# Output stores of the sync queue moved one slot later relative to the per-batch context and transposed-input loads

A Trainium2 kernel in raw Bass, reviewed for correctness before it was run.

## The reference

~~~python
import numpy as np
import jax
import jax.numpy as jnp
def _softmax(x, axis=-1):
    return jax.nn.softmax(x, axis=axis)
def _gelu(x):
    return jax.nn.gelu(x, approximate=True)
def _silu(x):
    return jax.nn.silu(x)
def _sigmoid(x):
    return jax.nn.sigmoid(x)
def _layernorm(x, axis=-1, eps=1e-05):
    m = jnp.mean(x, axis=axis, keepdims=True)
    v = jnp.var(x, axis=axis, keepdims=True)
    return (x - m) / jnp.sqrt(v + eps)
def _scatter_add(tgt, idx, src, axis=0):
    return tgt.at[idx].add(src)
def _segment_sum(src, seg, n):
    return jax.ops.segment_sum(src, seg, n)
kernel_name = 'mk_xattn_ffn_d1_seqx_r4_453614'
def setup_inputs(seed: int=0):
    np.random.seed(seed)
    _w = jnp.asarray
    def _rec_inputs():
        import jax
        import jax.numpy as jnp
        _rk = jax.random.key(seed)
        x = -0.000125 + 0.9999 * jax.random.normal(jax.random.fold_in(_rk, 1), (8, 512, 512), jnp.float32)
        _lenS = 512 - jax.random.randint(jax.random.fold_in(_rk, 7), (8,), 0, max(1, 512 // 4) + 1, jnp.int32)
        _lenS2 = 64 - jax.random.randint(jax.random.fold_in(_rk, 8), (8,), 0, max(1, 64 // 4) + 1, jnp.int32)
        _ctx_2048P = jax.random.normal(jax.random.fold_in(_rk, 11), (8, 16, 512), jnp.float32)
        _ctx_2048c = jax.random.dirichlet(jax.random.fold_in(_rk, 511), 0.3 * jnp.ones((16,), jnp.float32), (8, 64))
        _ctx_2048t = jnp.einsum('bsk,bkd->bsd', _ctx_2048c, _ctx_2048P)
        _ctx_2048t = _ctx_2048t * jax.lax.rsqrt(jnp.mean(jnp.square(_ctx_2048t)) + 1e-12) * 0.953939
        ctx_2048 = -0.000514642 + 1.00011 * (_ctx_2048t + 0.3 * jax.random.normal(jax.random.fold_in(_rk, 611), (8, 64, 512), jnp.float32))
        _validS = jnp.arange(512)[None, :] < _lenS[:, None]
        _validS2 = jnp.arange(64)[None, :] < _lenS2[:, None]
        _causal = jnp.tril(jnp.ones((512, 512), dtype=bool))
        mask_BxS2_bk0 = jnp.logical_not(jnp.broadcast_to(_validS2[:, :], (8, 64)))
        return (x, ctx_2048, mask_BxS2_bk0)
    x, ctx_2048, mask_BxS2_bk0 = _rec_inputs()
    def _L0_xattn_setup():
        import jax, jax.numpy as jnp
        import numpy as np
        key = jax.random.key(seed)
        k1, k2, k3 = jax.random.split(key, 3)
        B, S, D, M = (8, 512, 512, 128)
        hidden_states = jax.random.normal(k1, (B, S, D), dtype=jnp.float32)
        memory_tokens = jax.random.normal(k2, (B, M, D), dtype=jnp.float32)
        memory_mask = jax.random.randint(k3, (B, M), 0, 2).astype(jnp.bool_)
        return {'hidden_states': hidden_states, 'memory_tokens': memory_tokens, 'memory_mask': memory_mask}
    _L0_xattn_all = _L0_xattn_setup()
    _L0_xattn_in = {k: v for k, v in _L0_xattn_all.items() if k in ()}
    del _L0_xattn_all
    def _L0_ffn_setup():
        import jax, jax.numpy as jnp
        import numpy as np
        EPS = 1e-08
        def _rmsnorm(x, g):
            return g * (x * jax.lax.rsqrt(jnp.mean(x * x, axis=-1, keepdims=True) + EPS))
        def _act_quant(x):
            scale = 127.0 / jnp.clip(jnp.max(jnp.abs(x), axis=-1, keepdims=True), 0.0001, None)
            y = jnp.clip(jnp.round(x * scale), -128, 127) / scale
            return x + jax.lax.stop_gradient(y - x)
        def _ternary_quant(w):
            s = jnp.mean(jnp.abs(w))
            wq = jnp.round(jnp.tanh(w / (s + EPS))) * jnp.arctanh(s)
            return w + jax.lax.stop_gradient(wq - w)
        def _linear_bit(x, w, g):
            xq = _act_quant(_rmsnorm(x, g))
            wq = _ternary_quant(w)
            return jnp.einsum('bsd,od->bso', xq, wq)
        key = jax.random.key(seed)
        k = jax.random.split(key, 4)
        B, S, D, H = (4, 512, 512, 2048)
        std_up = float(np.sqrt(2.0 / (D + H)))
        std_dn = float(np.sqrt(2.0 / (H + D)))
        return {'x': jax.random.normal(k[0], (B, S, D), dtype=jnp.float32), 'w1': jax.random.normal(k[1], (H, D), dtype=jnp.float32) * std_up, 'g1': jnp.ones((D,), dtype=jnp.float32), 'w2': jax.random.normal(k[2], (H, D), dtype=jnp.float32) * std_up, 'g2': jnp.ones((D,), dtype=jnp.float32), 'w3': jax.random.normal(k[3], (D, H), dtype=jnp.float32) * std_dn, 'g3': jnp.ones((H,), dtype=jnp.float32)}
    _L0_ffn_all = _L0_ffn_setup()
    _L0_ffn_in = {k: v for k, v in _L0_ffn_all.items() if k in ('w1', 'g1', 'w2', 'g2', 'w3', 'g3')}
    del _L0_ffn_all
    return {'x': x, 'ctx_2048': ctx_2048, 'mask_BxS2_bk0': mask_BxS2_bk0, 'L0_ffn_w1': _L0_ffn_in['w1'], 'L0_ffn_g1': _L0_ffn_in['g1'], 'L0_ffn_w2': _L0_ffn_in['w2'], 'L0_ffn_g2': _L0_ffn_in['g2'], 'L0_ffn_w3': _L0_ffn_in['w3'], 'L0_ffn_g3': _L0_ffn_in['g3']}
def reference(x, ctx_2048, mask_BxS2_bk0, L0_ffn_w1, L0_ffn_g1, L0_ffn_w2, L0_ffn_g2, L0_ffn_w3, L0_ffn_g3):
    import jax
    import jax.numpy as jnp
    def _L0_xattn_ref(hidden_states, memory_tokens, memory_mask):
        import jax, jax.numpy as jnp
        import numpy as np
        B, S, D = hidden_states.shape
        scale = 1.0 / jnp.sqrt(jnp.asarray(D, hidden_states.dtype))
        scores = jnp.einsum('bsd,bmd->bsm', hidden_states, memory_tokens) * scale
        neg_inf = jnp.asarray(-1e+30, scores.dtype)
        scores = jnp.where(memory_mask[:, None, :], scores, neg_inf)
        attn = jax.nn.softmax(scores, axis=-1)
        readout = jnp.einsum('bsm,bmd->bsd', attn, memory_tokens)
        valid_b = jnp.any(memory_mask, axis=-1)
        out = jnp.where(valid_b[:, None, None], readout, jnp.zeros_like(readout))
        return out
    def _L0_ffn_ref(x, w1, g1, w2, g2, w3, g3):
        import jax, jax.numpy as jnp
        import numpy as np
        EPS = 1e-08
        def _rmsnorm(x, g):
            return g * (x * jax.lax.rsqrt(jnp.mean(x * x, axis=-1, keepdims=True) + EPS))
        def _act_quant(x):
            scale = 127.0 / jnp.clip(jnp.max(jnp.abs(x), axis=-1, keepdims=True), 0.0001, None)
            y = jnp.clip(jnp.round(x * scale), -128, 127) / scale
            return x + jax.lax.stop_gradient(y - x)
        def _ternary_quant(w):
            s = jnp.mean(jnp.abs(w))
            wq = jnp.round(jnp.tanh(w / (s + EPS))) * jnp.arctanh(s)
            return w + jax.lax.stop_gradient(wq - w)
        def _linear_bit(x, w, g):
            xq = _act_quant(_rmsnorm(x, g))
            wq = _ternary_quant(w)
            return jnp.einsum('bsd,od->bso', xq, wq)
        swish = jax.nn.silu(_linear_bit(x, w1, g1))
        x_v = _linear_bit(x, w2, g2)
        h = swish * x_v
        return _linear_bit(h, w3, g3)
    x = x + _L0_xattn_ref(_layernorm(x, axis=-1), ctx_2048, mask_BxS2_bk0)
    x = x + _L0_ffn_ref(_layernorm(x, axis=-1), L0_ffn_w1, L0_ffn_g1, L0_ffn_w2, L0_ffn_g2, L0_ffn_w3, L0_ffn_g3)
    return x
_drawn_inputs = setup_inputs
def setup_inputs(seed=0):
    import zlib
    import numpy as np
    out = dict(_drawn_inputs(seed))
    spreads = {'L0_ffn_g1': (1.0, 0.2), 'L0_ffn_g2': (1.0, 0.2), 'L0_ffn_g3': (1.0, 0.2)}
    factors = {}
    for name, (base, spread) in spreads.items():
        noise = np.random.default_rng([zlib.crc32(name.encode()), seed]).standard_normal(out[name].shape)
        drawn = base * np.exp(spread * noise) if base else spread * noise
        out[name] = jnp.asarray(drawn.astype(out[name].dtype))
    for name, factor in factors.items():
        out[name] = (out[name] * factor).astype(out[name].dtype)
    return out
~~~

## The kernel before

This version deadlocked:

~~~text
DeadlockException: Deadlock detected!
simulate(): machine quiescent with 6 timeline(s) still parked — deadlock:
  core 0 I-112: parked on SemWait { wait: SyncWait { sync_type: semaphore, id: 189, ant_name: Some("x2_made"), wait_mode: sem_ge_imm, wait_value: Some(3), wait_reg: None }, receive_overhead_ns: 0 }
  core 0 I-1172: parked on SemWait { wait: SyncWait { sync_type: semaphore, id: 169, ant_name: Some("up1_ps"), wait_mode: sem_ge_reg, wait_value: None, wait_reg: Some("Activation_tmp_1169") }, receive_overhead_ns: 4 }
  core 0 I-2135: parked on SemWait { wait: SyncWait { sync_type: semaphore, id: 111, ant_name: Some("ctxc_in"), wait_mode: sem_ge_reg, wait_value: None, wait_reg: Some("DVE_tmp_2132") }, receive_overhead_ns: 7 }
  core 0 I-2137: parked on DeviceAcquire { device: Engine { engine: DVE, component: WAIT_STAGE }, role: OTHER, parts: DeviceParts { mask: 65535, mode: 0 } }
  core 0 I-4835: parked on SemWait { wait: SyncWait { sync_type: semaphore, id: 172, ant_name: Some("hp_made"), wait_mode: sem_ge_reg, wait_value: None, wait_reg: Some("Pool_tmp_481") }, receive_overhead_ns: 8 }
  core 0 I-4873: parked on SemWait { wait: SyncWait { sync_type: semaphore, id: 135, ant_name: Some("cc_made"), wait_mode: sem_ge_reg, wait_value: None, wait_reg: Some("PE_tmp_3609") }, receive_overhead_ns: 12 }
  Core 0: DVE waits for SP, SP waits for DVE.
  The program has branches, so an instruction said to be still to come may never run.
[cut]
~~~

~~~python
from contextlib import ExitStack
import concourse.bass as bass
from concourse import mybir
ALU = mybir.AluOpType
ACT = mybir.ActivationFunctionType
AX_X = mybir.AxisListType.X
F32 = mybir.dt.float32
BF16 = mybir.dt.bfloat16
I16 = mybir.dt.int16
U8 = mybir.dt.uint8
P = 128
NEG = 1e30
LN_EPS = 1e-5
RMS_EPS = 1e-8
ACT_MAX_FLOOR = 1e-4
QMAX = 127.0
MAGIC = 1.5 * 2.0 ** 23
CODE = 0x4000
def bit_ffn_xattn(nc, x, xT, ctx_rows, mask, maskT, w1T, w2T, w3T, g1, g2, g3, out):
    B, S, D = x.shape
    M = ctx_rows.shape[1]
    H = g3.shape[0]
    KD = D // P
    KH = H // P
    TPB = S // P
    NT = B * TPB
    NCH = 4
    CH = H // NCH
    HB = 8
    HALF = HB * P
    NHALF = H // HALF
    LEAD = 2
    WC = 4
    WN = D * H // P // WC
    SPLIT = B // 2
    assert CH == 512 and KD * 2 == HB and TPB == 4 and 2 * M == P and D == 512
    with ExitStack() as ctx:
        def sb(name, shape, dt=F32):
            return ctx.enter_context(nc.sbuf_tensor(name, shape, dt))
        def ps(name, shape, dt=F32):
            return ctx.enter_context(nc.psum_tensor(name, shape, dt))
        def sem(name):
            return ctx.enter_context(nc.semaphore(name))
        X = sb("X", [P, NT * D])
        stageA = X[:, SPLIT * TPB * D:]
        stageB = sb("stageB", [P, KD * H])
        W1q = sb("W1q", [P, KD, H], BF16)
        W2q = sb("W2q", [P, KD, H], BF16)
        W3q = sb("W3q", [P, KH, D], BF16)
        xTs = sb("xTs", [P, KD, TPB, P])
        g12b = sb("g12b", [P, 2, D])
        g3b = sb("g3b", [P, H])
        ctxc = sb("ctxc", [M, D])
        ctxr = sb("ctxr", [P, D])
        cstat = sb("cstat", [M, 6])
        cmean = sb("cmean", [M, 2])
        cc = sb("cc", [M, D])
        ccT = sb("ccT", [P, KD, M])
        mask8 = sb("mask8", [P, B * M], U8)
        mask8T = sb("mask8T", [M, B], U8)
        mbias = sb("mbias", [P, B, M])
        maskf = sb("maskf", [P, B, M])
        mcol = sb("mcol", [M, B])
        valid = sb("valid", [P, B])
        xstat = sb("xstat", [P, TPB, 6])
        xmv = sb("xmv", [P, TPB, 2])
        xve = sb("xve", [P, TPB])
        xrs = sb("xrs", [P, TPB])
        rs = sb("rs", [P, TPB])
        sm = sb("sm", [P, TPB, M])
        smax = sb("smax", [P, TPB])
        nbias = sb("nbias", [P, TPB])
        prob = sb("prob", [P, TPB, M])
        psum_p = sb("psum_p", [P, TPB])
        rinv = sb("rinv", [P, TPB])
        rval = sb("rval", [P, TPB])
        probT = sb("probT", [P, TPB // 2, P])
        mhalf = sb("mhalf", [P, TPB])
        ones = sb("ones", [P, P])
        identf = sb("identf", [P, P])
        identb = sb("identb", [P, P], BF16)
        wabs = sb("wabs", [P, 3, WC])
        wsum = sb("wsum", [P, 3])
        ws = sb("ws", [P, 3])
        wse = sb("wse", [P, 3])
        winv = sb("winv", [P, 3])
        junk = sb("junk", [P, H], BF16)
        at = [sb(f"at{i}", [P, 3]) for i in range(8)]
        wc = sb("wc", [P, 3])
        astat = sb("astat", [P, 6])
        amv = sb("amv", [P, 2])
        avk = sb("avk", [P, 1])
        ak = sb("ak", [P, 1])
        xc = sb("xc", [P, D])
        ga = sb("ga", [P, 2, D])
        am = sb("am", [P, 2])
        aa = sb("aa", [P, 2])
        ar = sb("ar", [P, 2])
        af = sb("af", [P, 2])
        NZ = 4
        asc = [sb(f"asc{i}", [P, 2]) for i in range(NZ)]
        asq = [sb(f"asq{i}", [P, 1]) for i in range(NZ)]
        v12 = sb("v12", [P, 2, D])
        q12T = [sb(f"q12T{i}", [P, HB, P], BF16) for i in range(2)]
        sg = [sb(f"sg{i}", [P, CH]) for i in range(2)]
        hp, gh, v3 = (stageB[:, i * H:(i + 1) * H] for i in range(3))
        q3T = sb("q3T", [P, KH, P], BF16)
        hss = sb("hss", [P, NHALF])
        hm = sb("hm", [P, NCH])
        hs1 = sb("hs1", [P, 1])
        hm1 = sb("hm1", [P, 1])
        hve = sb("hve", [P, 1])
        hk = sb("hk", [P, 1])
        hkk = sb("hkk", [P, 1])
        ha = sb("ha", [P, 1])
        hr = sb("hr", [P, 1])
        hf = sb("hf", [P, 1])
        hsc = [sb(f"hsc{i}", [P, 1]) for i in range(2)]
        S1 = [ps(f"S1_{i}", [P, CH]) for i in range(2)]
        S2 = [ps(f"S2_{i}", [P, CH]) for i in range(2)]
        T = ps("T", [P, HB, P], BF16)
        DN = ps("DN", [P, D])
        R = [ps(f"R{i}", [P, D]) for i in range(2)]
        Tint = T[:].bitcast(I16)
        names = """const_zero const_ones const_mhalf ident_zero ident_f ident_b mask_in mask_f mask_ready valid_ready gains_in
            ctxc_in ctxr_in xT_in x_in
            w1_abs w2_abs w3_abs w_tot w_totred w_mean w_eps w_inv w1_tanh w2_tanh w3_tanh w1_q w2_q w3_q
            coef_step coef_ratio coef_ln coef_ready
            cc_stat cc_mean cc_made ccT_ps ccT_made x_stat x_mv x_ve x_rs rs_made
            scores_ps scores_made smax_made nbias_made prob_made rinv_made rval_made probT_ps probT_made
            ro_ps x1_made
            a_stat a_mv a_vk a_k a_xc a_ga a_am a_max a_r a_f a_sc a_sq v12_made t12_ps q12_made
            up1_ps up2_ps silu_made hp_made sq_made gh_made gh_max
            h_sum h_max h_ve h_k h_kk h_a h_r h_f h_sc v3_made t3_ps q3_made down_ps x2_made stored""".split()
        sems = {n: sem(n) for n in names}
        class Named:
            pass
        s = Named()
        s.__dict__.update(sems)
        w_in = [[sem(f"w{i + 1}_in_{k}") for k in range(WC)] for i in range(3)]
        def xtile(t):
            return X[:, bass.ds(t * D, D)]
        def lowhalf(v):
            return v.bitcast(BF16).rearrange("p (n two) -> p n two", two=2)[:, :, 0]
        block = ctx.enter_context(nc.Block())
        def batches(eng, slot):
            def four(b, **kw):
                for j in range(TPB):
                    slot(b, j, **kw)
            four(0, first=True, attn=True)
            with eng.Fori(1, B - LEAD) as b:
                four(b, attn=True)
            if LEAD > 1:
                with eng.Fori(B - LEAD, B - 1) as b:
                    four(b)
            four(B - 1, last=True)
        @block.sync
        def _(sp):
            def load_ctxc(a):
                if not (isinstance(a, int) and a == 0):
                    sp.wait_ge(s.cc_made, a)
                sp.dma_start(ctxc[:, :], ctx_rows[a]).then_inc(s.ctxc_in, 16)
            def load_ctxr(a):
                if not (isinstance(a, int) and a == 0):
                    sp.wait_ge(s.ro_ps, 2 * a)
                for h in range(2):
                    sp.dma_start(ctxr[h * M:(h + 1) * M, :], ctx_rows[a]).then_inc(s.ctxr_in, 16)
            def load_xT(a):
                if not (isinstance(a, int) and a == 0):
                    sp.wait_ge(s.scores_ps, a)
                sp.dma_start(xTs[:, :, :, :].rearrange("p k j q -> p (k j q)"), xT[a]).then_inc(s.xT_in, 16)
            def load_x(a):
                if not (isinstance(a, int) and a == 0):
                    sp.wait_ge(s.x_in, a * 16)
                dst = X[:, bass.ds(a * (TPB * D), TPB * D)]
                sp.dma_start(dst, x[a].rearrange("(p j) d -> p (j d)", p=P)).then_inc(s.x_in, 16)
            def load_w(dst, w, k, landed):
                sp.dma_start(dst[:, k * WN:(k + 1) * WN], w[:, k * WN:(k + 1) * WN]).then_inc(landed, 16)
            def store(b, j, t):
                sp.wait_ge(s.x2_made, t + 1)
                src = xtile(t)
                dst = out[b].rearrange("(p j) d -> p j d", p=P)[:, j, :]
                sp.dma_start(dst, src).then_inc(s.stored, 16)
            sp.dma_start(mask8[:, :], mask.partition_broadcast(P)).then_inc(s.mask_in, 16)
            sp.dma_start(mask8T[:, :], maskT).then_inc(s.mask_in, 16)
            load_ctxc(0)
            load_xT(0)
            load_x(0)
            load_ctxr(0)
            for k in range(WC):
                load_w(stageA, w1T, k, w_in[0][k])
            sp.dma_start(g12b[:, 0, :], g1.partition_broadcast(P)).then_inc(s.gains_in, 16)
            sp.dma_start(g12b[:, 1, :], g2.partition_broadcast(P)).then_inc(s.gains_in, 16)
            for k in range(WC):
                load_w(stageB[:, :], w2T, k, w_in[1][k])
            sp.dma_start(g3b[:, :], g3.partition_broadcast(P)).then_inc(s.gains_in, 16)
            for a in range(1, LEAD + 1):
                load_ctxc(a)
                load_xT(a)
                load_x(a)
                load_ctxr(a)
            for k in range(WC):
                sp.wait_ge(s.w1_q, k + 1)
                load_w(stageA, w3T, k, w_in[2][k])
            for a in range(LEAD + 1, SPLIT):
                load_x(a)
            sp.wait_ge(s.w3_q, WC)
            for a in range(SPLIT, B):
                load_x(a)
            def store_t(b, j):
                if j == 0:
                    store(b - 1, TPB - 1, b * TPB - 1)
                else:
                    store(b, j - 1, b * TPB + j - 1)
            def loads_for(b, a):
                load_ctxc(a)
                load_xT(a)
                load_ctxr(a)
            def four(b, first=False, loads=False):
                for j in range(TPB):
                    if not (first and j == 0):
                        store_t(b, j)
                    if loads and j == 3:
                        loads_for(b, b + LEAD + 1)
            four(0, first=True, loads=True)
            with sp.Fori(1, B - LEAD - 1) as b:
                four(b, loads=True)
            with sp.Fori(B - LEAD - 1, B) as b:
                four(b)
            store(B - 1, TPB - 1, NT - 1)
            sp.wait_ge(s.stored, 16 * NT)
        @block.gpsimd
        def _(pool):
            nc.gpsimd.memset(identf[:, :], 0.0).then_inc(s.ident_zero, 1)
            nc.gpsimd.memset(identb[:, :], 0.0).then_inc(s.ident_zero, 1)
            nc.gpsimd.memset(mhalf[:, :], -0.5).then_inc(s.const_mhalf, 1)
            pool.wait_ge(s.ident_zero, 2)
            for t, done in ((identf, s.ident_f), (identb, s.ident_b)):
                nc.gpsimd.affine_select(out=t[:, :], in_=t[:, :], compare_op=ALU.not_equal, fill=1.0, base=0,
                                        pattern=[[-1, P]], channel_multiplier=1).then_inc(done, 1)
            pool.wait_ge(s.const_mhalf, 1)
            def attention(a):
                pool.wait_ge(s.x_mv, a + 1)
                pool.nop(nofuse=True)
                nc.gpsimd.tensor_scalar(xve[:, :], xmv[:, :, 1], 1.0, LN_EPS, ALU.mult, ALU.add).then_inc(s.x_ve, 1)
                pool.wait_ge(s.x_ve, a + 1)
                nc.gpsimd.tensor_tensor(xrs[:, :], xve[:, :], mhalf[:, :], ALU.pow).then_inc(s.x_rs, 1)
                pool.wait_ge(s.x_rs, a + 1)
                pool.nop(nofuse=True)
                nc.gpsimd.tensor_scalar(rs[:, :], xrs[:, :], float(D) ** -0.5, 0.0, ALU.mult, ALU.add).then_inc(s.rs_made, 1)
            def stage_a(t):
                pool.wait_ge(s.a_mv, t + 1)
                pool.nop(nofuse=True)
                nc.gpsimd.tensor_scalar(avk[:, :], amv[:, 1:2], 1.0 + RMS_EPS, RMS_EPS * LN_EPS,
                                        ALU.mult, ALU.add).then_inc(s.a_vk, 1)
                pool.wait_ge(s.a_vk, t + 1)
                nc.gpsimd.tensor_tensor(ak[:, :], avk[:, :], mhalf[:, 0:1], ALU.pow).then_inc(s.a_k, 1)
            def round_12(t):
                pool.wait_ge(s.a_f, t + 1)
                if not (isinstance(t, int) and t == 0):
                    pool.wait_ge(s.t12_ps, t)
                for i in range(2):
                    pool.nop(nofuse=True)
                    nc.gpsimd.tensor_scalar(v12[:, i, :], ga[:, i, :], af[:, i:i + 1], MAGIC + CODE,
                                            ALU.mult, ALU.add).then_inc(s.v12_made, 1)
            def gain_3(t, n):
                pool.wait_ge(s.hp_made, NCH * t + n + 1)
                if not (isinstance(t, int) and t == 0):
                    pool.wait_ge(s.v3_made, NHALF * (t - 1) + n * NHALF // NCH + 1)
                part = slice(n * CH, (n + 1) * CH)
                nc.gpsimd.tensor_tensor(gh[:, part], hp[:, part], g3b[:, part], ALU.mult).then_inc(s.gh_made, 1)
            def stage_h(t, z):
                pool.wait_ge(s.h_sum, t + 1)
                pool.nop(nofuse=True)
                nc.gpsimd.tensor_scalar(hve[:, :], hs1[:, :], asq[z][:, :], RMS_EPS, ALU.mult, ALU.add).then_inc(s.h_ve, 1)
                pool.wait_ge(s.h_ve, t + 1)
                nc.gpsimd.tensor_tensor(hk[:, :], hve[:, :], mhalf[:, 0:1], ALU.pow).then_inc(s.h_k, 1)
            def round_3(t):
                pool.wait_ge(s.h_f, t + 1)
                for h in range(NHALF):
                    if not (isinstance(t, int) and t == 0):
                        pool.wait_ge(s.t3_ps, NHALF * (t - 1) + h + 1)
                    pool.nop(nofuse=True)
                    nc.gpsimd.tensor_scalar(v3[:, h * HALF:(h + 1) * HALF], gh[:, h * HALF:(h + 1) * HALF],
                                            hf[:, :], MAGIC + CODE, ALU.mult, ALU.add).then_inc(s.v3_made, 1)
            for a in range(LEAD):
                attention(a)
            for t in range(2):
                stage_a(t)
                round_12(t)
            def slot(b, j, first=False, last=False, attn=False):
                t = b * TPB + j
                ahead = not (last and j >= TPB - 2)
                gain_3(t, 0)
                if ahead:
                    stage_a(t + 2)
                gain_3(t, 1)
                if ahead:
                    round_12(t + 2)
                if attn and j == 0:
                    attention(b + LEAD)
                gain_3(t, 2)
                gain_3(t, 3)
                stage_h(t, j % NZ)
                round_3(t)
            batches(pool, slot)
        @block.scalar
        def _(act):
            def attention_ccT(a):
                act.wait_ge(s.ccT_ps, a + 1)
                if not (isinstance(a, int) and a == 0):
                    act.wait_ge(s.scores_ps, a)
                nc.scalar.copy(ccT[:, :, :].rearrange("p k m -> p (k m)"), R[0][:, 0:KD * M]).then_inc(s.ccT_made, 1)
            def attention_exp(a):
                act.wait_ge(s.nbias_made, a + 1)
                if not (isinstance(a, int) and a == 0):
                    act.wait_ge(s.probT_ps, a)
                for j in range(TPB):
                    nc.scalar.activation(prob[:, j, :], sm[:, j, :], ACT.Exp, bias=nbias[:, j:j + 1],
                                         scale=rs[:, j:j + 1], accum_out=psum_p[:, j:j + 1]).then_inc(s.prob_made, 1)
            def attention_probT(a):
                act.wait_ge(s.probT_ps, a + 1)
                nc.scalar.copy(probT[:, :, :].rearrange("p i q -> p (i q)"), R[0][:, 0:TPB // 2 * P])\
                    .then_inc(s.probT_made, 1)
            def evac_12(t, q):
                act.wait_ge(s.t12_ps, t + 1)
                nc.scalar.activation(q12T[q][:, :, :].rearrange("p k q -> p (k q)"), Tint.rearrange("p k q -> p (k q)"),
                                     ACT.Copy, bias=-float(CODE)).then_inc(s.q12_made, 1)
            def evac_3(t, h):
                act.wait_ge(s.t3_ps, NHALF * t + h + 1)
                if not (isinstance(t, int) and t == 0):
                    act.wait_ge(s.down_ps, t)
                nc.scalar.activation(q3T[:, h * HB:(h + 1) * HB, :].rearrange("p k q -> p (k q)"),
                                     Tint.rearrange("p k q -> p (k q)"), ACT.Copy, bias=-float(CODE)).then_inc(s.q3_made, 1)
            def silu(t, n, z):
                act.wait_ge(s.up1_ps, NCH * t + n + 1)
                if not (isinstance(t, int) and NCH * t + n < 2):
                    act.wait_ge(s.hp_made, NCH * t + n - 1)
                nc.scalar.activation(sg[n % 2][:, :], S1[n % 2][:, :], ACT.Silu, scale=asc[z][:, 0:1])\
                    .then_inc(s.silu_made, 1)
            def square(t, h):
                act.wait_ge(s.hp_made, NCH * t + (h + 1) * NCH // NHALF)
                if not (isinstance(t, int) and t == 0):
                    act.wait_ge(s.h_sum, t)
                nc.scalar.activation(junk[:, h * HALF:(h + 1) * HALF], hp[:, h * HALF:(h + 1) * HALF], ACT.Square,
                                     accum_out=hss[:, h:h + 1]).then_inc(s.sq_made, 1)
            def weight_tanh(i, src, k, inv, done):
                chunk = src[:, k * WN:(k + 1) * WN]
                nc.scalar.activation(chunk, chunk, ACT.Tanh, scale=winv[:, i:i + 1]).then_inc(done, 1)
            def weight_abs(i, src, k, landed, done):
                unused = (W1q, W2q, W3q)[i][:, :, :].rearrange("p k n -> p (k n)")
                act.wait_ge(landed, 16)
                nc.scalar.activation(unused[:, k * WN:(k + 1) * WN], src[:, k * WN:(k + 1) * WN], ACT.Abs,
                                     accum_out=wabs[:, i, k:k + 1]).then_inc(done, 1)
            attention_ccT(0)
            attention_exp(0)
            attention_probT(0)
            for k in range(WC):
                weight_abs(0, stageA, k, w_in[0][k], s.w1_abs)
            act.wait_ge(s.w_inv, 1)
            for k in range(WC):
                weight_tanh(0, stageA, k, winv, s.w1_tanh)
            for k in range(WC):
                weight_abs(1, stageB[:, :], k, w_in[1][k], s.w2_abs)
            act.wait_ge(s.w_inv, 2)
            for k in range(WC):
                weight_tanh(1, stageB[:, :], k, winv, s.w2_tanh)
            for a in range(1, LEAD):
                attention_ccT(a)
                attention_exp(a)
                attention_probT(a)
            act.wait_ge(s.coef_ratio, 1)
            nc.scalar.activation(at[6][:, 0:2], at[5][:, 0:2], ACT.Ln).then_inc(s.coef_ln, 1)
            evac_12(0, 0)
            for k in range(WC):
                weight_abs(2, stageA, k, w_in[2][k], s.w3_abs)
            act.wait_ge(s.w_inv, 3)
            for k in range(WC):
                weight_tanh(2, stageA, k, winv, s.w3_tanh)
            act.wait_ge(s.coef_ratio, 2)
            nc.scalar.activation(at[6][:, 2:3], at[5][:, 2:3], ACT.Ln).then_inc(s.coef_ln, 1)
            def slot(b, j, first=False, last=False, attn=False):
                t = b * TPB + j
                old = not (first and j == 0)
                silu(t, 0, j % NZ)
                if old:
                    evac_3(t - 1, 0)
                silu(t, 1, j % NZ)
                square(t, 0)
                if attn and j == 0:
                    attention_ccT(b + LEAD)
                if attn and j == 1:
                    attention_exp(b + LEAD)
                if attn and j == 2:
                    attention_probT(b + LEAD)
                if old:
                    evac_3(t - 1, 1)
                silu(t, 2, j % NZ)
                if not (last and j == TPB - 1):
                    evac_12(t + 1, (j + 1) % 2)
                silu(t, 3, j % NZ)
                square(t, 1)
            batches(act, slot)
            for h in range(NHALF):
                evac_3(NT - 1, h)
        @block.vector
        def _(dve):
            nc.vector.memset(ones[:, :], 1.0).then_inc(s.const_ones, 1)
            dve.wait_ge(s.mask_in, 32)
            nc.vector.tensor_scalar(mbias[:, :, :].rearrange("p b m -> p (b m)"), mask8[:, :], NEG, -NEG,
                                    ALU.mult, ALU.add).then_inc(s.mask_ready, 1)
            nc.vector.tensor_copy(mcol[:, :], mask8T[:, :]).then_inc(s.mask_ready, 1)
            nc.vector.tensor_copy(maskf[:, :, :].rearrange("p b m -> p (b m)"), mask8[:, :]).then_inc(s.mask_f, 1)
            dve.wait_ge(s.mask_f, 1)
            nc.vector.tensor_reduce(valid[:, :], maskf[:, :, :], AX_X, ALU.max).then_inc(s.valid_ready, 1)
            dve.wait_ge(s.mask_ready, 2)
            def attention_cc(a):
                dve.wait_ge(s.ctxc_in, 16 * (a + 1))
                nc.vector.bn_stats(cstat[:, :], ctxc[:, :]).then_inc(s.cc_stat, 1)
                dve.wait_ge(s.cc_stat, a + 1)
                dve.nop(nofuse=True)
                nc.vector.bn_aggr(cmean[:, :], cstat[:, :]).then_inc(s.cc_mean, 1)
                dve.wait_ge(s.cc_mean, a + 1)
                if not (isinstance(a, int) and a == 0):
                    dve.wait_ge(s.ccT_ps, a)
                nc.vector.tensor_scalar(cc[:, :], ctxc[:, :], cmean[:, 0:1], mcol[:, bass.ds(a, 1)],
                                        ALU.subtract, ALU.mult).then_inc(s.cc_made, 1)
            def attention_xstat(a):
                dve.wait_ge(s.x_in, 16 * (a + 1))
                for j in range(TPB):
                    nc.vector.bn_stats(xstat[:, j, :], xtile(a * TPB + j)).then_inc(s.x_stat, 1)
                dve.wait_ge(s.x_stat, TPB * (a + 1))
                for j in range(TPB):
                    if j == 0:
                        dve.nop(nofuse=True)
                    ins = nc.vector.bn_aggr(xmv[:, j, :], xstat[:, j, :])
                ins.then_inc(s.x_mv, 1)
            def attention_softmax(a):
                dve.wait_ge(s.scores_ps, a + 1)
                bias = mbias[:, bass.ds(a, 1), :].broadcast_to([P, TPB, M])
                nc.vector.tensor_tensor(sm[:, :, :], R[1][:, 0:TPB * M].rearrange("p (j m) -> p j m", j=TPB), bias,
                                        ALU.add).then_inc(s.scores_made, 1)
                dve.wait_ge(s.scores_made, a + 1)
                nc.vector.tensor_reduce(smax[:, :], sm[:, :, :], AX_X, ALU.max).then_inc(s.smax_made, 1)
                dve.wait_ge(s.smax_made, a + 1)
                dve.wait_ge(s.rs_made, a + 1)
                nc.vector.scalar_tensor_tensor(out=nbias[:, :], in0=smax[:, :], scalar=-1.0, in1=rs[:, :],
                                               op0=ALU.mult, op1=ALU.mult).then_inc(s.nbias_made, 1)
            def attention_norm(a):
                dve.wait_ge(s.prob_made, TPB * (a + 1))
                nc.vector.reciprocal(rinv[:, :], psum_p[:, :]).then_inc(s.rinv_made, 1)
                dve.wait_ge(s.rinv_made, a + 1)
                nc.vector.tensor_scalar(rval[:, :], rinv[:, :], valid[:, bass.ds(a, 1)], None, ALU.mult)\
                    .then_inc(s.rval_made, 1)
            def attention_x1(a, i):
                if i == 0:
                    dve.wait_ge(s.rval_made, a + 1)
                dve.wait_ge(s.ro_ps, 2 * a + i + 1)
                for e in range(2):
                    xt = xtile(a * TPB + 2 * i + e)
                    nc.vector.scalar_tensor_tensor(out=xt, in0=R[e][:, :], scalar=rval[:, 2 * i + e:2 * i + e + 1],
                                                   in1=xt, op0=ALU.mult, op1=ALU.add).then_inc(s.x1_made, 1)
            def stage_a_stat(t):
                dve.wait_ge(s.x1_made, t + 1)
                nc.vector.bn_stats(astat[:, :], xtile(t)).then_inc(s.a_stat, 1)
                dve.wait_ge(s.a_stat, t + 1)
                if not (isinstance(t, int) and t == 0):
                    dve.wait_ge(s.a_vk, t)
                dve.nop(nofuse=True)
                nc.vector.bn_aggr(amv[:, :], astat[:, :]).then_inc(s.a_mv, 1)
                dve.wait_ge(s.a_mv, t + 1)
                nc.vector.tensor_scalar(xc[:, :], xtile(t), amv[:, 0:1], None, ALU.subtract).then_inc(s.a_xc, 1)
            def stage_a_max(t):
                dve.wait_ge(s.a_xc, t + 1)
                if not (isinstance(t, int) and t == 0):
                    dve.wait_ge(s.v12_made, 2 * t)
                for i in range(2):
                    nc.vector.tensor_tensor(ga[:, i, :], xc[:, :], g12b[:, i, :], ALU.mult).then_inc(s.a_ga, 1)
                dve.wait_ge(s.a_ga, 2 * (t + 1))
                nc.vector.tensor_reduce(am[:, :], ga[:, :, :], AX_X, ALU.max, apply_absolute_value=True)\
                    .then_inc(s.a_am, 1)
            def stage_a_small(t, z):
                dve.wait_ge(s.a_am, t + 1)
                dve.wait_ge(s.a_k, t + 1)
                nc.vector.tensor_scalar(aa[:, :], am[:, :], ak[:, :], ACT_MAX_FLOOR, ALU.mult, ALU.max).then_inc(s.a_max, 1)
                dve.wait_ge(s.a_max, t + 1)
                nc.vector.reciprocal(ar[:, :], aa[:, :]).then_inc(s.a_r, 1)
                if not (isinstance(t, int) and t < NZ):
                    dve.wait_ge(s.silu_made, NCH * (t - NZ + 1))
                nc.vector.tensor_tensor(asc[z][:, :], aa[:, :], wc[:, 0:2], ALU.mult).then_inc(s.a_sc, 1)
                dve.wait_ge(s.a_r, t + 1)
                nc.vector.tensor_scalar(af[:, :], ar[:, :], ak[:, :], QMAX, ALU.mult, ALU.mult).then_inc(s.a_f, 1)
                dve.wait_ge(s.a_sc, t + 1)
                nc.vector.tensor_scalar(asq[z][:, :], asc[z][:, 1:2], asc[z][:, 1:2], 1.0 / H, ALU.mult, ALU.mult)\
                    .then_inc(s.a_sq, 1)
            def gate(t, n):
                dve.wait_ge(s.silu_made, NCH * t + n + 1)
                dve.wait_ge(s.up2_ps, NCH * t + n + 1)
                if not (isinstance(t, int) and t == 0):
                    dve.wait_ge(s.sq_made, NHALF * (t - 1) + n * NHALF // NCH + 1)
                nc.vector.tensor_tensor(hp[:, n * CH:(n + 1) * CH], sg[n % 2][:, :], S2[n % 2][:, :], ALU.mult)\
                    .then_inc(s.hp_made, 1)
            def max_3(t, n):
                dve.wait_ge(s.gh_made, NCH * t + n + 1)
                nc.vector.tensor_reduce(hm[:, n:n + 1], gh[:, n * CH:(n + 1) * CH], AX_X, ALU.max,
                                        apply_absolute_value=True).then_inc(s.gh_max, 1)
            def stage_h_small(t, z, q):
                dve.wait_ge(s.sq_made, NHALF * (t + 1))
                nc.vector.tensor_tensor(hs1[:, :], hss[:, 0:1], hss[:, 1:2], ALU.add).then_inc(s.h_sum, 1)
                dve.wait_ge(s.gh_max, NCH * (t + 1))
                nc.vector.tensor_reduce(hm1[:, :], hm[:, :], AX_X, ALU.max).then_inc(s.h_max, 1)
                dve.wait_ge(s.h_k, t + 1)
                nc.vector.tensor_tensor(hkk[:, :], hk[:, :], asc[z][:, 1:2], ALU.mult).then_inc(s.h_kk, 1)
                dve.wait_ge(s.h_kk, t + 1)
                dve.wait_ge(s.h_max, t + 1)
                nc.vector.tensor_scalar(ha[:, :], hm1[:, :], hkk[:, :], ACT_MAX_FLOOR, ALU.mult, ALU.max).then_inc(s.h_a, 1)
                dve.wait_ge(s.h_a, t + 1)
                nc.vector.reciprocal(hr[:, :], ha[:, :]).then_inc(s.h_r, 1)
                dve.wait_ge(s.h_r, t + 1)
                nc.vector.tensor_scalar(hf[:, :], hr[:, :], hkk[:, :], QMAX, ALU.mult, ALU.mult).then_inc(s.h_f, 1)
                nc.vector.tensor_tensor(hsc[q][:, :], ha[:, :], wc[:, 2:3], ALU.mult).then_inc(s.h_sc, 1)
            def result(t, q):
                dve.wait_ge(s.down_ps, t + 1)
                dve.wait_ge(s.h_sc, t + 1)
                xt = xtile(t)
                nc.vector.scalar_tensor_tensor(out=xt, in0=DN[:, :], scalar=hsc[q][:, :], in1=xt, op0=ALU.mult,
                                               op1=ALU.add).then_inc(s.x2_made, 1)
            def weight_mean(i, n):
                dve.wait_ge(s.w_tot, n)
                nc.vector.tensor_reduce(wsum[:, i:i + 1], R[0][:, 0:WC], AX_X, ALU.add).then_inc(s.w_totred, 1)
                dve.wait_ge(s.w_totred, n)
                nc.vector.tensor_scalar(ws[:, i:i + 1], wsum[:, i:i + 1], 1.0 / (D * H), None, ALU.mult).then_inc(s.w_mean, 1)
                dve.wait_ge(s.w_mean, n)
                nc.vector.tensor_scalar(wse[:, i:i + 1], ws[:, i:i + 1], RMS_EPS, None, ALU.add).then_inc(s.w_eps, 1)
                dve.wait_ge(s.w_eps, n)
                nc.vector.reciprocal(winv[:, i:i + 1], wse[:, i:i + 1]).then_inc(s.w_inv, 1)
            def weight_round(src, dst, k, done_tanh, done):
                dve.wait_ge(done_tanh, k + 1)
                nc.vector.tensor_scalar(dst[:, k * WN:(k + 1) * WN], src[:, k * WN:(k + 1) * WN], MAGIC, MAGIC,
                                        ALU.add, ALU.subtract).then_inc(done, 1)
            steps = [0]
            def step(ins):
                steps[0] += 1
                ins.then_inc(s.coef_step, 1)
                dve.wait_ge(s.coef_step, steps[0])
            def coefficient(c0, c1, n):
                sv = ws[:, c0:c1]
                s2, h, num, den, blend, ratio, lnr, big = (a[:, c0:c1] for a in at)
                step(nc.vector.tensor_scalar(num, sv, 1.0, None, ALU.add))
                step(nc.vector.tensor_scalar(den, sv, -1.0, 1.0, ALU.mult, ALU.add))
                step(nc.vector.reciprocal(blend, den))
                nc.vector.tensor_tensor(ratio, num, blend, ALU.mult).then_inc(s.coef_ratio, 1)
                step(nc.vector.tensor_tensor(s2, sv, sv, ALU.mult))
                step(nc.vector.tensor_scalar(h, s2, 1.0 / 17, None, ALU.mult))
                for k in range(15, 1, -2):
                    step(nc.vector.scalar_tensor_tensor(out=h, in0=h, scalar=1.0 / k, in1=s2, op0=ALU.add, op1=ALU.mult))
                step(nc.vector.scalar_tensor_tensor(out=h, in0=h, scalar=1.0, in1=sv, op0=ALU.add, op1=ALU.mult))
                dve.wait_ge(s.coef_ratio, n)
                step(nc.vector.tensor_scalar(blend, sv, 0.25, None, ALU.is_lt))
                step(nc.vector.tensor_tensor(h, h, blend, ALU.mult))
                step(nc.vector.tensor_scalar(num, blend, -0.5, 0.5, ALU.mult, ALU.add))
                dve.wait_ge(s.coef_ln, n)
                step(nc.vector.tensor_tensor(big, num, lnr, ALU.mult))
                step(nc.vector.tensor_tensor(big, big, h, ALU.add))
                nc.vector.tensor_scalar(wc[:, c0:c1], big, 1.0 / QMAX, None, ALU.mult).then_inc(s.coef_ready, 1)
                dve.wait_ge(s.coef_ready, n)
            W1f = W1q[:, :, :].rearrange("p k n -> p (k n)")
            W2f = W2q[:, :, :].rearrange("p k n -> p (k n)")
            W3f = W3q[:, :, :].rearrange("p k n -> p (k n)")
            dve.wait_ge(s.valid_ready, 1)
            attention_cc(0)
            attention_xstat(0)
            attention_softmax(0)
            attention_norm(0)
            for i in range(2):
                attention_x1(0, i)
            weight_mean(0, 1)
            for k in range(WC):
                weight_round(stageA, W1f, k, s.w1_tanh, s.w1_q)
            weight_mean(1, 2)
            for k in range(WC):
                weight_round(stageB, W2f, k, s.w2_tanh, s.w2_q)
            for a in range(1, LEAD):
                attention_cc(a)
                attention_xstat(a)
                attention_softmax(a)
                attention_norm(a)
                for i in range(2):
                    attention_x1(a, i)
            coefficient(0, 2, 1)
            dve.wait_ge(s.gains_in, 48)
            for t in range(2):
                stage_a_stat(t)
                stage_a_max(t)
                stage_a_small(t, t)
            weight_mean(2, 3)
            for k in range(WC):
                weight_round(stageA, W3f, k, s.w3_tanh, s.w3_q)
            coefficient(2, 3, 2)
            def slot(b, j, first=False, last=False, attn=False):
                t = b * TPB + j
                ahead = not (last and j >= TPB - 2)
                gate(t, 0)
                if ahead:
                    stage_a_stat(t + 2)
                gate(t, 1)
                if not (first and j < 2):
                    result(t - 2, j % 2)
                max_3(t, 0)
                if ahead:
                    stage_a_max(t + 2)
                gate(t, 2)
                max_3(t, 1)
                if ahead:
                    stage_a_small(t + 2, (j + 2) % NZ)
                if attn:
                    a = b + LEAD
                    if j == 0:
                        attention_xstat(a)
                        attention_softmax(a)
                    if j == 2:
                        attention_norm(a)
                        attention_x1(a, 0)
                    if j == 3:
                        attention_x1(a, 1)
                gate(t, 3)
                max_3(t, 2)
                max_3(t, 3)
                stage_h_small(t, j % NZ, j % 2)
            def slot_cc(b, j, first=False, last=False, attn=False):
                if attn and j == 0:
                    attention_cc(b + LEAD)
                slot(b, j, first, last, attn)
            batches(dve, slot_cc)
            result(NT - 2, 0)
            result(NT - 1, 1)
        @block.tensor
        def _(pe):
            pe.wait_ge(s.ident_f, 1)
            pe.wait_ge(s.ident_b, 1)
            pe.wait_ge(s.const_ones, 1)
            def attention_ccT(a):
                pe.wait_ge(s.cc_made, a + 1)
                if not (isinstance(a, int) and a == 0):
                    pe.wait_ge(s.x1_made, TPB * a)
                pe.nop(nofuse=True)
                for k in range(KD):
                    mm = nc.tensor.transpose(R[0][:, k * M:(k + 1) * M], cc[:, k * P:(k + 1) * P], identf[0:M, 0:M])
                mm.then_inc(s.ccT_ps, 1)
            def attention_scores(a):
                pe.wait_ge(s.ccT_made, a + 1)
                pe.wait_ge(s.xT_in, 16 * (a + 1))
                for j in range(TPB):
                    for k in range(KD):
                        mm = nc.tensor.matmul(R[1][:, j * M:(j + 1) * M], xTs[:, k, j, :], ccT[:, k, :],
                                              start=(k == 0), stop=(k == KD - 1))
                mm.then_inc(s.scores_ps, 1)
            def attention_probT(a):
                pe.wait_ge(s.prob_made, TPB * (a + 1))
                for i in range(TPB // 2):
                    mm = nc.tensor.transpose(R[0][:, i * P:(i + 1) * P],
                                             prob[:, 2 * i:2 * i + 2, :].rearrange("p j m -> p (j m)"), identf[:, :])
                mm.then_inc(s.probT_ps, 1)
            def attention_readout(a, i):
                if i == 0:
                    pe.wait_ge(s.probT_made, a + 1)
                    pe.wait_ge(s.ctxr_in, 32 * (a + 1))
                else:
                    pe.wait_ge(s.x1_made, TPB * a + 2)
                for e in range(2):
                    mm = nc.tensor.matmul(R[e][:, :], probT[e * M:(e + 1) * M, i, :], ctxr[e * M:(e + 1) * M, :],
                                          start=True, stop=True)
                mm.then_inc(s.ro_ps, 1)
            def weight_total(i, n, done):
                pe.wait_ge(done, WC)
                pe.wait_ge(s.x1_made, TPB if i == 0 else TPB * (LEAD if i == 2 else 1))
                if n > 1:
                    pe.wait_ge(s.w_totred, n - 1)
                nc.tensor.matmul(R[0][:, 0:WC], ones[:, :], wabs[:, i, :], start=True, stop=True).then_inc(s.w_tot, 1)
            def transpose_12(t):
                pe.wait_ge(s.v12_made, 2 * (t + 1))
                if isinstance(t, int) and t == 0:
                    pass
                elif isinstance(t, int) and t == 1:
                    pe.wait_ge(s.q12_made, 1)
                else:
                    pe.wait_ge(s.q3_made, NHALF * (t - 1))
                for i in range(2):
                    codes = lowhalf(v12[:, i, :])
                    for k in range(KD):
                        mm = nc.tensor.transpose(T[:, i * KD + k, :], codes[:, k * P:(k + 1) * P], identb[:, :])
                mm.then_inc(s.t12_ps, 1)
            def transpose_3(t, h):
                pe.wait_ge(s.v3_made, NHALF * t + h + 1)
                if h == 0:
                    pe.wait_ge(s.q12_made, t + 2) if not (isinstance(t, int) and t == NT - 1) else pe.wait_ge(s.q12_made, NT)
                else:
                    pe.wait_ge(s.q3_made, NHALF * t + h)
                codes = lowhalf(v3[:, h * HALF:(h + 1) * HALF])
                for k in range(HB):
                    mm = nc.tensor.transpose(T[:, k, :], codes[:, k * P:(k + 1) * P], identb[:, :])
                mm.then_inc(s.t3_ps, 1)
            def up(t, n, q):
                if n == 0:
                    pe.wait_ge(s.q12_made, t + 1)
                for i, (bank, w, done, used) in enumerate(((S1, W1q, s.up1_ps, s.silu_made), (S2, W2q, s.up2_ps, s.hp_made))):
                    if not (isinstance(t, int) and NCH * t + n < 2):
                        pe.wait_ge(used, NCH * t + n - 1)
                    for k in range(KD):
                        mm = nc.tensor.matmul(bank[n % 2][:, :], q12T[q][:, i * KD + k, :], w[:, k, n * CH:(n + 1) * CH],
                                              start=(k == 0), stop=(k == KD - 1))
                    mm.then_inc(done, 1)
            def down(t):
                pe.wait_ge(s.q3_made, NHALF * (t + 1))
                if not (isinstance(t, int) and t == 0):
                    pe.wait_ge(s.x2_made, t)
                for k in range(KH):
                    mm = nc.tensor.matmul(DN[:, :], q3T[:, k, :], W3q[:, k, :], start=(k == 0), stop=(k == KH - 1))
                mm.then_inc(s.down_ps, 1)
            def attention(a):
                attention_ccT(a)
                attention_scores(a)
                attention_probT(a)
                for i in range(2):
                    attention_readout(a, i)
            attention(0)
            weight_total(0, 1, s.w1_abs)
            weight_total(1, 2, s.w2_abs)
            pe.wait_ge(s.w_totred, 2)
            for a in range(1, LEAD):
                attention(a)
            transpose_12(0)
            weight_total(2, 3, s.w3_abs)
            pe.wait_ge(s.w1_q, WC)
            pe.wait_ge(s.w2_q, WC)
            pe.wait_ge(s.w_totred, 3)
            def slot(b, j, first=False, last=False, attn=False):
                t = b * TPB + j
                old = not (first and j == 0)
                q = j % 2
                up(t, 0, q)
                if old:
                    transpose_3(t - 1, 0)
                if attn and j == 0:
                    attention_ccT(b + LEAD)
                up(t, 1, q)
                if attn and j == 0:
                    attention_scores(b + LEAD)
                if attn and j == 2:
                    attention_probT(b + LEAD)
                if attn and j == 3:
                    attention_readout(b + LEAD, 1)
                if old:
                    transpose_3(t - 1, 1)
                up(t, 2, q)
                if attn and j == 2:
                    attention_readout(b + LEAD, 0)
                if not (last and j == TPB - 1):
                    transpose_12(t + 1)
                up(t, 3, q)
                if first and j == 1:
                    pe.wait_ge(s.w3_q, WC)
                if old:
                    down(t - 1)
            batches(pe, slot)
            for h in range(NHALF):
                transpose_3(NT - 1, h)
            down(NT - 1)
def kernel(**inputs):
    import numpy as np
    import concourse.bacc as bacc
    from concourse.bass_utils import run_bass_kernel_spmd
    P_ = 128
    x = np.asarray(inputs["x"])
    Bn, Sn, Dn = x.shape
    Tn = Sn // P_
    mask = np.asarray(inputs["mask_BxS2_bk0"]).view(np.uint8)
    def blocks(w):
        K, N = w.shape
        return np.ascontiguousarray(w.reshape(K // P_, P_, N).transpose(1, 0, 2).reshape(P_, K // P_ * N))
    arrays = {
        "x": np.ascontiguousarray(x),
        "xT": np.ascontiguousarray(x.reshape(Bn, P_, Tn, Dn // P_, P_).transpose(0, 4, 3, 2, 1)).reshape(Bn, P_, Dn // P_ * Sn),
        "ctx": np.ascontiguousarray(inputs["ctx_2048"]),
        "mask": np.ascontiguousarray(mask).reshape(-1),
        "maskT": np.ascontiguousarray(mask.T),
        "w1T": blocks(np.asarray(inputs["L0_ffn_w1"]).T),
        "w2T": blocks(np.asarray(inputs["L0_ffn_w2"]).T),
        "w3T": blocks(np.asarray(inputs["L0_ffn_w3"]).T),
        "g1": np.ascontiguousarray(inputs["L0_ffn_g1"]),
        "g2": np.ascontiguousarray(inputs["L0_ffn_g2"]),
        "g3": np.ascontiguousarray(inputs["L0_ffn_g3"]),
    }
    nc = bacc.Bacc("TRN2", target_bir_lowering=False, num_devices=1)
    args = [nc.dram_tensor(f"in_{n}", a.shape, mybir.dt.from_np(a.dtype), kind="ExternalInput").ap()
            for n, a in arrays.items()]
    out = nc.dram_tensor("out_x2", (Bn, Sn, Dn), F32, kind="ExternalOutput").ap()
    bit_ffn_xattn(nc, *args, out)
    r = run_bass_kernel_spmd(nc, [{f"in_{n}": a for n, a in arrays.items()}], core_ids=[0])
    return r.results[0]["out_x2"]
~~~

## The change

The sync engine writes finished tiles back to DRAM and, once per batch, fetches the context rows and transposed input for the batch three ahead. The vector engine produces the result of tile t-2 during slot t. The change makes the sync queue store tile t-2 in slot t as well, so that each batch's loads are issued after a store whose tile is ready by then. The last two tiles are stored after the loops.

~~~diff
--- before.py
+++ after.py
@@ -207,28 +207,29 @@
             sp.wait_ge(s.w3_q, WC)
             for a in range(SPLIT, B):
                 load_x(a)
             def store_t(b, j):
-                if j == 0:
-                    store(b - 1, TPB - 1, b * TPB - 1)
+                if j < 2:
+                    store(b - 1, j + TPB - 2, b * TPB + j - 2)
                 else:
-                    store(b, j - 1, b * TPB + j - 1)
+                    store(b, j - 2, b * TPB + j - 2)
             def loads_for(b, a):
                 load_ctxc(a)
                 load_xT(a)
                 load_ctxr(a)
             def four(b, first=False, loads=False):
                 for j in range(TPB):
-                    if not (first and j == 0):
+                    if not (first and j < 2):
                         store_t(b, j)
                     if loads and j == 3:
                         loads_for(b, b + LEAD + 1)
             four(0, first=True, loads=True)
             with sp.Fori(1, B - LEAD - 1) as b:
                 four(b, loads=True)
             with sp.Fori(B - LEAD - 1, B) as b:
                 four(b)
-            store(B - 1, TPB - 1, NT - 1)
+            for j in range(TPB - 2, TPB):
+                store(B - 1, j, NT - TPB + j)
             sp.wait_ge(s.stored, 16 * NT)
         @block.gpsimd
         def _(pool):
             nc.gpsimd.memset(identf[:, :], 0.0).then_inc(s.ident_zero, 1)
~~~

## The check

The check is the build for the chip, then a run in the instruction-level simulator with its race detector on. The run must end, and the outputs must be finite and agree with the reference within bounds. The ways it can end:

A. it passes
B. a data race: two accesses to the same memory (SBUF, PSUM or DRAM) that nothing orders, a PSUM bank conflict among them
C. a semaphore race: a wait that different increments can meet, or an increment or clear that is not ordered with a wait and can change what the wait sees
D. deadlock or hang: instructions wait on each other for ever, whether the build finds the cycle, the simulator stops, or the run times out
E. NaN or inf turns up in an output or on the way
F. wrong values: finite, but they differ from the reference by more than the check allows
G. a read of memory that was never written or still holds another tile's data, or an access out of bounds
H. the build refuses the kernel: no space, an operand or instruction that the hardware rules do not allow, or a check of the builder such as low-precision accumulation
I. the chip stops the program with an error

## The review, before the run

**The old cycle.** SP ran `store(0, 2, 2)`, which waits for `x2_made` 3, before `loads_for(0, 3)`. DVE makes that third result in slot (1,0). In that slot `attention_cc(3)` comes first and waits for `ctxc_in` 64, so each side waited on the other.

**The new order in batch 0.** At j=2 SP stores tile 0 (`x2_made` 1), and at j=3 tile 1 (`x2_made` 2). `result(1)` runs in slot 3 on DVE, before `attention_cc(3)`. The loads for batch 3 are therefore reachable.

**General b.**
- `loads_for(b, b+3)` follows the store of tile 4b+1, whose result is made in slot 4b+3. The first consumer is `attention_cc(b+3)`, in slot 4b+4.
- `load_ctxc` needs `cc_made` b+3, from slot (b,0). `load_xT` needs `scores_ps` b+3, from slot (b,0). `load_ctxr` needs `ro_ps` 2(b+3), from PE's slot (b,3).
- None of these depends on a later SP instruction.

**Store coverage.** Batch 0 stores t=0,1. For b=1..7 the stores are 4b-2 to 4b+1, which is 2..29. The final loop stores 30 and 31. That is 32 stores, and `16 * NT` is 512. The indices agree: j=0,1 use rows 2,3 of batch b-1, and j=2,3 use rows 0,1 of batch b. At b=1 the smallest tile is 2, so no index is negative.

**Load coverage.** The prologue loads a=0..2, batch 0 loads 3, and `Fori(1, 5)` loads 4..7. DVE consumes 2..7 in the main loop.

**Slot (b,0) with b≥1.** This is the least trusted place, because the earlier run stopped there. It is the first slot to combine `old` with the ccT and score work.
- PE `attention_scores` needs `ccT_made`. ACT reaches that copy after `square(t,0)`, which needs `hp_made` 4t+2. `gate(t,1)` needs `up(t,1)`, issued before the scores.
- `transpose_3(t-1,1)` needs `v3_made` 2t from the previous slot's `round_3`, and `q3_made` 2t-1 from `evac_3(t-1,0)`.
- `result(t-2)` needs `down_ps` t-1, issued at the end of PE's slot t-1. `down(t-1)` needs `x2_made` t-1.
- Softmax needs `rs_made`. Pool's `attention` follows `round_12(t+2)`, which needs `a_f` t+3 and `t12_ps` t+2. Both are reached before the softmax blocks anything they need.

No cycle was found. Slots (b,2) and (b,3) order the readouts through `probT_made` and `x1_made` 4a+2.

**Reuse of buffers.**
- X tile t is final once `x2_made` reaches t+1. Stores read it and nothing writes it later.
- `ctxc`, `xTs` and `ctxr` are overwritten only after the last reader's count.
- `hp` is safe: `sq_made` covers ACT, and DVE's own `max_3` waits on `gh_made` cover Pool.
- `gh` is safe through `v3_made` and `hp_made`. `hf` is safe because `gh_made` follows Pool's `v3_made` waits.
- `asc` has four slots, guarded by `silu_made` 4(t-3). `q12T` alternates, and ACT has seen `up1_ps` for tile t before overwriting tile t-1's copy.
- x tiles 16..31 alias `stageA`, and those loads wait for `w3_q` 4.

**PSUM.** S1, S2, T, DN and R use 2+2+1+1+2 = 8 banks. T alternates through `q12_made` and `q3_made`. DN is protected by `x2_made`. R[0] and R[1] are protected by `x1_made`, `ccT_made`, `prob_made` and `probT_made`. By the Trainium skill's PSUM page, a start flag clears bits and not data, so the four sequential score groups in R[1] are sound.

**Semaphores.** Shared DMA counters are waited on at full totals (`mask_in` 32, `gains_in` 48, `ctxr_in` 32 per batch, `stored` 512). `x_in` has one load in flight at a time.

**Numerics.** Unchanged. Centring the context equals centring x in the dot product. Codes 0x4000±127 survive the bf16 transpose. One doubt is a batch with nothing selected: sm is -1e30, and `nbias` cancels it exactly only if scale-and-add rounds its product first. The ScalarE page reports a single rounding on silicon, and the simulator's behaviour is not shown.

**Chances:** A 0.85, B 0.04, C 0.02, D 0.03, E 0.02, F 0.02, G 0.01, H 0.005, I 0.005.

Forecast: A

## The result

The version produced NaN or inf.

~~~text
NonfiniteError: dt.float32@sm_set:[[256, 128], [1, 64]]_acted has 3456 nonfinite elements, 42.1875%
~~~

## The repair

A later version passed the same check. Against the failing version:

~~~diff
--- before.py
+++ after.py
@@ -69,7 +69,7 @@
         rs = sb("rs", [P, TPB])
         sm = sb("sm", [P, TPB, M])
         smax = sb("smax", [P, TPB])
-        nbias = sb("nbias", [P, TPB])
+        sd = sb("sd", [P, TPB, M])
         prob = sb("prob", [P, TPB, M])
         psum_p = sb("psum_p", [P, TPB])
         rinv = sb("rinv", [P, TPB])
@@ -102,9 +102,9 @@
         asq = [sb(f"asq{i}", [P, 1]) for i in range(NZ)]
         v12 = sb("v12", [P, 2, D])
         q12T = [sb(f"q12T{i}", [P, HB, P], BF16) for i in range(2)]
-        sg = [sb(f"sg{i}", [P, CH]) for i in range(2)]
+        sg = [stageB[:, 3 * H + i * CH:3 * H + (i + 1) * CH] for i in range(2)]
         hp, gh, v3 = (stageB[:, i * H:(i + 1) * H] for i in range(3))
-        q3T = sb("q3T", [P, KH, P], BF16)
+        q3T = stageB[:, 3 * H + 2 * CH:4 * H].bitcast(BF16).rearrange("p (k q) -> p k q", q=P)
         hss = sb("hss", [P, NHALF])
         hm = sb("hm", [P, NCH])
         hs1 = sb("hs1", [P, 1])
@@ -127,7 +127,7 @@
             w1_abs w2_abs w3_abs w_tot w_totred w_mean w_eps w_inv w1_tanh w2_tanh w3_tanh w1_q w2_q w3_q
             coef_step coef_ratio coef_ln coef_ready
             cc_stat cc_mean cc_made ccT_ps ccT_made x_stat x_mv x_ve x_rs rs_made
-            scores_ps scores_made smax_made nbias_made prob_made rinv_made rval_made probT_ps probT_made
+            scores_ps scores_made smax_made sd_made prob_made rinv_made rval_made probT_ps probT_made
             ro_ps x1_made
             a_stat a_mv a_vk a_k a_xc a_ga a_am a_max a_r a_f a_sc a_sq v12_made t12_ps q12_made
             up1_ps up2_ps silu_made hp_made sq_made gh_made gh_max
@@ -313,11 +313,12 @@
                     act.wait_ge(s.scores_ps, a)
                 nc.scalar.copy(ccT[:, :, :].rearrange("p k m -> p (k m)"), R[0][:, 0:KD * M]).then_inc(s.ccT_made, 1)
             def attention_exp(a):
-                act.wait_ge(s.nbias_made, a + 1)
+                act.wait_ge(s.rs_made, a + 1)
+                act.wait_ge(s.sd_made, a + 1)
                 if not (isinstance(a, int) and a == 0):
                     act.wait_ge(s.probT_ps, a)
                 for j in range(TPB):
-                    nc.scalar.activation(prob[:, j, :], sm[:, j, :], ACT.Exp, bias=nbias[:, j:j + 1],
+                    nc.scalar.activation(prob[:, j, :], sd[:, j, :], ACT.Exp,
                                          scale=rs[:, j:j + 1], accum_out=psum_p[:, j:j + 1]).then_inc(s.prob_made, 1)
             def attention_probT(a):
                 act.wait_ge(s.probT_ps, a + 1)
@@ -444,9 +445,11 @@
                 dve.wait_ge(s.scores_made, a + 1)
                 nc.vector.tensor_reduce(smax[:, :], sm[:, :, :], AX_X, ALU.max).then_inc(s.smax_made, 1)
                 dve.wait_ge(s.smax_made, a + 1)
-                dve.wait_ge(s.rs_made, a + 1)
-                nc.vector.scalar_tensor_tensor(out=nbias[:, :], in0=smax[:, :], scalar=-1.0, in1=rs[:, :],
-                                               op0=ALU.mult, op1=ALU.mult).then_inc(s.nbias_made, 1)
+                if not (isinstance(a, int) and a == 0):
+                    dve.wait_ge(s.prob_made, TPB * a)
+                nc.vector.tensor_tensor(sd[:, :, :], sm[:, :, :],
+                                        smax[:, :].rearrange("p (j o) -> p j o", o=1).broadcast_to([P, TPB, M]),
+                                        ALU.subtract).then_inc(s.sd_made, 1)
             def attention_norm(a):
                 dve.wait_ge(s.prob_made, TPB * (a + 1))
                 nc.vector.reciprocal(rinv[:, :], psum_p[:, :]).then_inc(s.rinv_made, 1)
~~~

## Which parts matter

Each of these was run through the same check:

- only the part of the repair at lines 105 to 107 (from `sg = [sb(f"sg{i}", [P, CH]) for i in range(2)]`) of the failing version: produced NaN or inf, as before
- the repair without its part at lines 105 to 107 (from `sg = [sb(f"sg{i}", [P, CH]) for i in range(2)]`) of the failing version: was refused by the build ("AssertionError: ran out of SBUF while allocating tensor q3T (dt.bfloat16[128, 16, 128]); need 4096B, have 3680B (base=225664, top=229344) /   line 802, in kernel: bit_ffn_xattn(nc, *args, out) /   line 107, in bit_ffn_xattn: q3T = sb("q3T", [P, KH, P], BF16)")

## Why

**The lines.** The fault is in the softmax, which the change did not touch. DVE computes `nbias` as smax × -1 × rs, and ACT then runs `nc.scalar.activation(prob[:, j, :], sm[:, j, :], ACT.Exp, bias=nbias[:, j:j + 1],` with `scale=rs[:, j:j + 1]`. The maximum is therefore subtracted after scaling, inside the activation's scale-and-add.

**The arithmetic.** Take a batch in which no context position is selected.
- `mbias` is -1e30 in every column, and the scores are 0 because `mcol` zeroes `cc`. So `sm` and `smax` are both -1e30.
- `nbias` is the product 1e30·rs, rounded to fp32. With rs near 512^-0.5 = 0.044, that product is about 4.4e28, where one fp32 step is 2^72, about 4.7e21.
- With a single rounding, scale·in + bias is the rounded product minus the exact product. This is a leftover of up to about 2.4e21 in size instead of 0.
- A positive leftover makes exp overflow. A negative one makes exp 0.

The leftover depends on rs, hence on the partition, and is the same for all 64 columns. The message fits. The slice has 128 × 64 = 8192 elements, and 3456 is exactly 54 whole rows of 64, about half of the 128. Splitting by columns would give 27 per row. The inputs select at most 16 columns and leave at least 48, so 27 does not fit.

**Why it shows now.** In the earlier run ACT was parked on a register-valued wait for `up1_ps`. Waits in `four(0, ...)` are immediates, so ACT was already inside a `Fori` and past the exps of batches 0, 1 and 2. If the inputs and checks were the same, the empty batch is one of 3 to 7. In that case the deadlock kept the run from reaching it, and the store change only let the run go that far.

**The repair.** `sd` is `sm` minus `smax`, taken by DVE before any scaling. For an empty row -1e30 minus -1e30 is exactly 0, so exp gives 1 and the row sum is 64. `rval` is then 1/64 times a `valid` of 0, which leaves x unchanged as the reference requires. In other batches the unselected columns stay near -1e30 and give 0. This cures the arithmetic and does not merely quiet the check.

The waits follow the new dataflow. ACT now waits for `rs_made` and `sd_made`. DVE's new wait on `prob_made` repeats what `attention_norm` of the preceding batch already waited for.

The `sg` and `q3T` lines have no part in the numerics. Run alone, they still gave NaN or inf. Without them the build ran out of SBUF at `q3T`, needing 4096 bytes and having 3680. They only make room for `sd`, which takes 1024 bytes per partition, by using the last quarter of `stageB`.

**Not settled.** The message does not name the batch, say whether the bad elements are inf or NaN, or print rs. No run is shown of the softmax hunks without the space change in a version that builds.

## On a chip

Yes, harm on a chip is likely for inputs with an empty batch: the Trainium skill's ScalarE page reports that scale and bias are applied as one fused multiply-add with a single rounding, measured on trn2, so the same leftover would appear. By the code, rows with a positive leftover carry overflowed probabilities into the readout, and rows with a negative one have a zero sum before `reciprocal`, so multiplying by a `valid` of 0 need not give 0. No chip run is shown.

## The review in hindsight

The review named the cause and then chose another letter. Its Numerics paragraph says "`nbias` cancels it exactly only if scale-and-add rounds its product first", yet it gave E 0.02.

Two steps went wrong. First, it wrote that "the simulator's behaviour is not shown" and left the doubt there, although the only evidence it cited was a single rounding. The size was not worked out: a half step at 4.4e28 is about 2.4e21, which exp cannot survive in either direction. It also did not ask whether an empty batch occurs. `_lenS2` is 64 minus a draw from 0 to 16, so a batch has no selected position with chance 1/17, and at least one of eight does with chance about 38%.

Second, "Unchanged" was treated as reassurance. The earlier version had deadlocked, so its run had not reached the softmax of batches 3 to 7.

The trace of the store order was sound: the repaired version keeps that order and passed.

## What to carry to other kernels

When a softmax subtracts its maximum through the activation's bias, work out the leftover for a fully masked row: with a fill of 1e30 and a single-rounding scale-and-add, it can be a rounding error far larger than exp can take. Subtracting the maximum from the unscaled scores first makes that row exactly 0. After a deadlock is repaired, treat all the code beyond the old stopping point as never run, numerics included. A multiply by a zero validity flag after the exp does not protect against an inf made before it.
